# A change to a kernel

A Trainium2 kernel in Tile for eight cores. Each change is traced through the code before it is run; then its result is given, and at the end why.

## The reference

~~~python
import numpy as np
import jax
import jax.numpy as jnp
def _softmax(x, axis=-1):
    return jax.nn.softmax(x, axis=axis)
def _gelu(x):
    return jax.nn.gelu(x, approximate=True)
def _silu(x):
    return jax.nn.silu(x)
def _sigmoid(x):
    return jax.nn.sigmoid(x)
def _layernorm(x, axis=-1, eps=1e-05):
    m = jnp.mean(x, axis=axis, keepdims=True)
    v = jnp.var(x, axis=axis, keepdims=True)
    return (x - m) / jnp.sqrt(v + eps)
def _scatter_add(tgt, idx, src, axis=0):
    return tgt.at[idx].add(src)
def _segment_sum(src, seg, n):
    return jax.ops.segment_sum(src, seg, n)
kernel_name = 'mk_adj_ffn_d1_adj_r2_ceccd5'
def setup_float32(seed: int=0):
    np.random.seed(seed)
    _w = jnp.asarray
    def _rec_inputs():
        import jax
        import jax.numpy as jnp
        _gk = jax.random.key(0)
        x = -0.0002928 + 1 * jax.random.normal(jax.random.fold_in(_gk, 1), (16, 512, 128), jnp.float32)
        _a = jax.random.bernoulli(jax.random.fold_in(_gk, 2), 0.03125, (16, 512, 512))
        _a = jnp.logical_or(_a, jnp.swapaxes(_a, -1, -2))
        _a = jnp.logical_or(_a, jnp.eye(512, dtype=bool))
        _af = _a.astype(jnp.float32)
        _af = _af * jax.random.uniform(jax.random.fold_in(_gk, 3), (16, 512, 512), jnp.float32, 0.05, 1)
        adj = _af
        return (x, adj)
    x, adj = _rec_inputs()
    def _L0_gnn_setup():
        import jax, jax.numpy as jnp
        import numpy as np
        key = jax.random.key(0)
        k1, k2, k3, k4 = jax.random.split(key, 4)
        B, N, F_in, F_out = (8, 1024, 128, 128)
        x = jax.random.normal(k1, (B, N, F_in), dtype=jnp.float32)
        adj = jax.random.uniform(k2, (B, N, N), dtype=jnp.float32)
        stdv = 1.0 / np.sqrt(F_out)
        weight = jax.random.uniform(k3, (F_in, F_out), dtype=jnp.float32, minval=-stdv, maxval=stdv)
        bias = jax.random.uniform(k4, (F_out,), dtype=jnp.float32, minval=-stdv, maxval=stdv)
        return {'x': x, 'adj': adj, 'weight': weight, 'bias': bias}
    _L0_gnn_all = _L0_gnn_setup()
    _L0_gnn_in = {k: v for k, v in _L0_gnn_all.items() if k in ('weight', 'bias')}
    del _L0_gnn_all
    def _L0_ffn_setup():
        import jax, jax.numpy as jnp
        import numpy as np
        TOP_K = 2
        LN_EPS = 1e-05
        key = jax.random.key(0)
        ks = jax.random.split(key, 8)
        B, S, D, E, H = (16, 512, 128, 8, 512)
        x = jax.random.normal(ks[0], (B, S, D), dtype=jnp.float32)
        Wr = jax.random.normal(ks[1], (D, E), dtype=jnp.float32) * 0.1
        br = jnp.zeros((E,), dtype=jnp.float32)
        ln_g = jnp.ones((E, D), dtype=jnp.float32)
        ln_b = jnp.zeros((E, D), dtype=jnp.float32)
        W1 = jax.random.normal(ks[2], (E, D, H), dtype=jnp.float32) * (1.0 / np.sqrt(D))
        b1 = jnp.zeros((E, H), dtype=jnp.float32)
        W2 = jax.random.normal(ks[3], (E, H, D), dtype=jnp.float32) * (1.0 / np.sqrt(H))
        b2 = jnp.zeros((E, D), dtype=jnp.float32)
        return {'x': x, 'Wr': Wr, 'br': br, 'ln_g': ln_g, 'ln_b': ln_b, 'W1': W1, 'b1': b1, 'W2': W2, 'b2': b2}
    _L0_ffn_all = _L0_ffn_setup()
    _L0_ffn_in = {k: v for k, v in _L0_ffn_all.items() if k in ('Wr', 'br', 'ln_g', 'ln_b', 'W1', 'b1', 'W2', 'b2')}
    del _L0_ffn_all
    return {'x': x, 'adj': adj, 'L0_gnn_weight': _L0_gnn_in['weight'], 'L0_gnn_bias': _L0_gnn_in['bias'], 'L0_ffn_Wr': _L0_ffn_in['Wr'], 'L0_ffn_br': _L0_ffn_in['br'], 'L0_ffn_ln_g': _L0_ffn_in['ln_g'], 'L0_ffn_ln_b': _L0_ffn_in['ln_b'], 'L0_ffn_W1': _L0_ffn_in['W1'], 'L0_ffn_b1': _L0_ffn_in['b1'], 'L0_ffn_W2': _L0_ffn_in['W2'], 'L0_ffn_b2': _L0_ffn_in['b2']}
def reference_float32(x, adj, L0_gnn_weight, L0_gnn_bias, L0_ffn_Wr, L0_ffn_br, L0_ffn_ln_g, L0_ffn_ln_b, L0_ffn_W1, L0_ffn_b1, L0_ffn_W2, L0_ffn_b2):
    import jax
    import jax.numpy as jnp
    def _L0_gnn_ref(x, adj, weight, bias):
        import jax, jax.numpy as jnp
        import numpy as np
        support = jnp.einsum('bni,io->bno', x, weight)
        out = jnp.einsum('bnm,bmo->bno', adj, support)
        return out + bias
    def _L0_ffn_ref(x, Wr, br, ln_g, ln_b, W1, b1, W2, b2):
        import jax, jax.numpy as jnp
        import numpy as np
        TOP_K = 2
        LN_EPS = 1e-05
        B, S, D = x.shape
        N = B * S
        xt = x.reshape(N, D)
        logits = xt @ Wr + br
        probs = jax.nn.softmax(logits, axis=-1)
        top_p, top_idx = jax.lax.top_k(probs, TOP_K)
        weights = top_p / top_p.sum(axis=-1, keepdims=True)
        mu = xt.mean(axis=-1, keepdims=True)
        var = ((xt - mu) ** 2).mean(axis=-1, keepdims=True)
        xn = (xt - mu) * jax.lax.rsqrt(var + LN_EPS)
        xe = xn[None, :, :] * ln_g[:, None, :] + ln_b[:, None, :]
        h = jax.nn.gelu(jnp.einsum('end,edh->enh', xe, W1) + b1[:, None, :], approximate=False)
        y = jnp.einsum('enh,ehd->end', h, W2) + b2[:, None, :]
        y_tok = jnp.transpose(y, (1, 0, 2))
        sel = jnp.take_along_axis(y_tok, top_idx[:, :, None], axis=1)
        out = (weights[:, :, None] * sel).sum(axis=1)
        return out.reshape(B, S, D)
    x = x + _L0_gnn_ref(_layernorm(x, axis=-1), adj, L0_gnn_weight, L0_gnn_bias)
    x = x + _L0_ffn_ref(_layernorm(x, axis=-1), L0_ffn_Wr, L0_ffn_br, L0_ffn_ln_g, L0_ffn_ln_b, L0_ffn_W1, L0_ffn_b1, L0_ffn_W2, L0_ffn_b2)
    return x
_drawn_inputs = setup_float32
def setup_float32(seed=0):
    import zlib
    import numpy as np
    out = dict(_drawn_inputs(seed))
    spreads = {'L0_ffn_br': (0.0, 0.1),
     'L0_ffn_ln_g': (1.0, 0.2),
     'L0_ffn_ln_b': (0.0, 0.355),
     'L0_ffn_b1': (0.0, 0.357),
     'L0_ffn_b2': (0.0, 0.1)}
    factors = {}
    for name, (base, spread) in spreads.items():
        noise = np.random.default_rng([zlib.crc32(name.encode()), seed]).standard_normal(out[name].shape)
        drawn = base * np.exp(spread * noise) if base else spread * noise
        out[name] = jnp.asarray(drawn.astype(out[name].dtype))
    for name, factor in factors.items():
        out[name] = (out[name] * factor).astype(out[name].dtype)
    return out
def setup_inputs():
    return {k: jnp.asarray(v).astype(jnp.bfloat16) for k, v in setup_float32(0).items()}
def reference(**inputs):
    out = reference_float32(**{k: v.astype(jnp.float32) for k, v in inputs.items()})
    return jax.tree.map(lambda v: v.astype(jnp.bfloat16), out)
~~~

## The kernel

This version passes the check below.

~~~python
import contextlib
import ml_dtypes
import numpy as np
import concourse.bass as bass
import concourse.tile as tile
from concourse import mybir
from concourse.replica_groups import get_cc_xor_peer_info
BF = mybir.dt.bfloat16
F32 = mybir.dt.float32
ALU = mybir.AluOpType
ACTF = mybir.ActivationFunctionType
ENG = mybir.EngineType
EPS = 1e-5
E, D, H, NT, NB = 8, 128, 512, 4, 2
def input_shard_spec():
    ax = ("core_a", "core_b", "hbm")
    return {"x": (ax, None, None), "adj": (ax, None, None)}
def kernel(tc, ins, outs):
    nc = tc.nc
    ins = {k: v[tuple(slice(None) for _ in v.shape)] for k, v in ins.items()}
    x, adj, out = ins["x"], ins["adj"], outs[0][:, :, :]
    c_np = np.zeros((128, 256), dtype=np.float32)
    c_np[:, :128] = np.eye(128)
    c_np[:, 128:] = np.eye(128)
    c_np[127, 128:] = -1.0
    c_np[:, 255] = 0.0
    c_d = nc.inline_tensor(c_np.astype(ml_dtypes.bfloat16), name="const_c")
    with contextlib.ExitStack() as st:
        cp = st.enter_context(tc.sbuf_pool(name="cp", bufs=1))
        wk = st.enter_context(tc.sbuf_pool(name="wk", bufs=2))
        hp = st.enter_context(tc.sbuf_pool(name="hp", bufs=4))
        psX = st.enter_context(tc.psum_pool(name="psX", bufs=1))
        psZ = st.enter_context(tc.psum_pool(name="psZ", bufs=1))
        psH = st.enter_context(tc.psum_pool(name="psH", bufs=2))
        psY = st.enter_context(tc.psum_pool(name="psY", bufs=2))
        def T(name, shape, dt=BF):
            return cp.tile(shape, dt, name=name)
        xA = [T(f"xA{b}", [128, NT, D]) for b in range(NB)]
        xB1, xb1, biasb = T("xB1", [128, NT, D]), T("xb1", [128, NT, D], F32), T("biasb", [128, D])
        xb0 = T("xb0", [128, NT, D], F32)
        b1s, selb = T("b1s", [E, H]), T("selb", [E, E, 128])
        adjT = [T(f"adjT{b}", [128, NT, 512]) for b in range(NB)]
        xT = [T(f"xT{b}", [128, 1, 512]) for b in range(NB)]
        W, Wr, WT = T("W", [128, D]), T("Wr", [128, E]), T("WT", [128, D])
        cst_c = T("cst_c", [128, 256])
        ident, Mc = cst_c[:, 0:128], cst_c[:, 128:256]
        pack, packT = T("pack", [128, 128]), T("packT", [128, 33])
        brb = T("brb", [128, E])
        W1, W2 = T("W1", [128, E, H]), T("W2", [128, E, NT, D])
        b1z, B32 = T("b1z", [128, E, H]), T("B32", [NT * E, NT, D])
        L, W1f = T("L", [128, E, 128]), T("W1f", [128, E, NT, D])
        wwh, wwl, cst = T("wwh", [128, E]), T("wwl", [128, E]), T("cst", [128, 16], F32)
        ones = T("ones", [128, 512])
        epst = T("epst", [128, 2], F32)
        xn0 = [T(f"xn0_{b}", [128, NT, D]) for b in range(NB)]
        xn = [T(f"xn{b}", [128, NT, D]) for b in range(NB)]
        zT = [T(f"zT{b}", [128, NT, 128]) for b in range(NB)]
        xnT = [T(f"xnT{b}", [128, 512]) for b in range(NB)]
        G = [T(f"G{b}", [128, NT, E], F32) for b in range(NB)]
        Gb = [T(f"Gb{b}", [128, NT, E]) for b in range(NB)]
        GT = [T(f"GT{b}", [NT * E, 128]) for b in range(NB)]
        acc = [T(f"acc{b}", [128, NT, D], F32) for b in range(NB)]
        pieces = [(0, 0, 4), (1, 0, 2), (1, 2, 2)]
        fin = [T(f"fin{i}", [128, n, D]) for i, (b, t0, n) in enumerate(pieces)]
        recv = [T(f"recv{i}", [128, 7, n, D]) for i, (b, t0, n) in enumerate(pieces)]
        mv1 = [T(f"mv1_{b}", [128, NT, 2], F32) for b in range(NB)]
        mv2 = [T(f"mv2_{b}", [128, NT, 2], F32) for b in range(NB)]
        r1 = [T(f"r1_{b}", [128, NT], F32) for b in range(NB)]
        ru = [T(f"ru_{b}", [128, NT, 2], F32) for b in range(NB)]
        V, P, A, PE = nc.vector, nc.gpsimd, nc.scalar, nc.tensor
        man = tc.manual_schedule(engines={ENG.PE, ENG.Activation, ENG.DVE, ENG.Pool, ENG.SP})
        man.__enter__()
        w1v = ins["L0_ffn_W1"].rearrange("e d h -> d e h")
        w2v = ins["L0_ffn_W2"].rearrange("e (c p) d -> p e c d", c=NT)
        mhalf = T("mhalf", [128, NT, 2], F32)
        warm = T("warm", [128, 2], F32)
        x0v = x[0].rearrange("(t p) d -> p t d", p=128)
        P.memset(pack[:], 0.0)
        V.memset(epst[:, 0:1], EPS)
        V.memset(epst[:, 1:2], EPS * EPS)
        V.memset(ones[:].bitcast(F32), float(np.array([0x3F803F80], np.uint32).view(np.float32)[0]))
        nc.sync.dma_start(out=xA[0][:, 0:2], in_=x0v[:, 0:2])
        nc.scalar.dma_start(out=xA[0][:, 2:4], in_=x0v[:, 2:4])
        nc.sync.dma_start_transpose(out=adjT[0][:, :, 0:256], in_=adj[0][0:256])
        nc.scalar.dma_start(out=cst_c[:], in_=c_d[:])
        A.activation(warm[:], epst[:], ACTF.Abs_reciprocal_sqrt)
        P.dma_start(out=pack[0:8], in_=ins["L0_ffn_ln_g"][:, :])
        P.dma_start(out=pack[8:16], in_=ins["L0_ffn_ln_b"][:, :])
        P.dma_start(out=pack[32:33], in_=ins["L0_gnn_bias"][None, :])
        P.dma_start(out=b1s[:], in_=ins["L0_ffn_b1"][:, :])
        P.dma_start(out=biasb[:], in_=ins["L0_gnn_bias"][None, :].broadcast_to([128, D]))
        nc.sync.dma_start_transpose(out=adjT[0][:, :, 256:512], in_=adj[0][256:512])
        nc.scalar.dma_start(out=W1[:, 0:1], in_=w1v[:, 0:1])
        nc.scalar.dma_start(out=W[:], in_=ins["L0_gnn_weight"][:, :])
        P.dma_start(out=Wr[:], in_=ins["L0_ffn_Wr"][:, :])
        nc.sync.dma_start_transpose(out=xT[0][:], in_=x[0])
        nc.sync.dma_start(out=W1[:, 1:2], in_=w1v[:, 1:2])
        nc.sync.dma_start(out=W1[:, 2:4], in_=w1v[:, 2:4])
        nc.sync.dma_start(out=W2[:, 0:2], in_=w2v[:, 0:2])
        nc.sync.dma_start(out=xA[1][:], in_=x[1].rearrange("(t p) d -> p t d", p=128))
        nc.sync.dma_start_transpose(out=adjT[1][:], in_=adj[1])
        nc.sync.dma_start(out=W1[:, 4:6], in_=w1v[:, 4:6])
        nc.sync.dma_start_transpose(out=xT[1][:], in_=x[1])
        nc.sync.dma_start(out=W2[:, 2:4], in_=w2v[:, 2:4])
        nc.sync.dma_start(out=xB1[:], in_=x[1].rearrange("(p t) d -> p t d", t=NT))
        nc.sync.dma_start(out=W1[:, 6:8], in_=w1v[:, 6:8])
        nc.sync.dma_start(out=W2[:, 4:8], in_=w2v[:, 4:8])
        P.dma_start(out=brb[:], in_=ins["L0_ffn_br"][None, :].broadcast_to([128, E]))
        V.memset(mhalf[:], -0.5)
        V.memset(selb[:].bitcast(F32), 0.0)
        for b in range(NB):
            V.memset(xn[b][:, :, 127:128], 1.0)
        def junk(n, cols=512):
            jp = psY.tile([128, 512], F32, name="jp", tag="py")
            for _ in range(n):
                PE.matmul(jp[:, 0:cols], lhsT=ones[:, 0:128], rhs=ones[:, 0:cols], start=True, stop=True)
        def bn(mv, src, ts):
            s6 = wk.tile([128, NT, 6], F32, name="s6")
            for t in ts:
                V.bn_stats(s6[:, t], src(t))
            for t in ts:
                V.bn_aggr(mv[:, t], s6[:, t])
        def ln1_apply(b, eng, ts=range(NT)):
            for t in ts:
                eng.tensor_scalar(xn0[b][:, t], xA[b][:, t], mv1[b][:, t, 0:1], r1[b][:, t : t + 1],
                                  op0=ALU.subtract, op1=ALU.mult)
        def adj_cols(b, m, t0, nt):
            if b == 0:
                return adjT[0][:, m, t0 * 128 : (t0 + nt) * 128]
            return adjT[b][:, m, :].rearrange("p (q t) -> p t q", t=NT)[:, t0 : t0 + nt]
        def x_cols(b):
            if b == 0:
                return xT[0][:, 0, :].rearrange("p (t q) -> p t q", t=NT)
            return xT[b][:, 0, :].rearrange("p (q t) -> p t q", t=NT)
        def lg_mm(b, lg):
            xTv = x_cols(b)
            for t in range(NT):
                PE.matmul(lg[:, t], lhsT=zT[b][:, t], rhs=wwh[:], start=True, stop=False)
                PE.matmul(lg[:, t], lhsT=zT[b][:, t], rhs=wwl[:], start=False, stop=False)
                PE.matmul(lg[:, t], lhsT=xTv[:, t], rhs=Wr[:], start=False, stop=True)
        def ln2_apply(b, src, ts):
            for t in ts:
                V.tensor_scalar(xn[b][:, t, 0:127], src(t)[:, 0:127], mv2[b][:, t, 0:1], ru[b][:, t, 1:2],
                                op0=ALU.subtract, op1=ALU.mult)
        def xn_tr(b, tp, ts):
            for k, t in enumerate(ts):
                PE.transpose(tp[:, k * 128 : (k + 1) * 128], xn[b][:, t, :], ident)
        def routing(b, lg):
            sh = [128, NT, E]
            rl, t1, rl2, rl3, rl4 = (wk.tile(sh, F32, name=f"rl{k}") for k in range(5))
            V.tensor_tensor(rl[:], lg[:], cst[:, 8:16].unsqueeze(1).broadcast_to(sh), op=ALU.add)
            V.tensor_tensor(t1[:], cst[:, 0:8].unsqueeze(1).broadcast_to(sh), mv2[b][:, :, 0:1].broadcast_to(sh), op=ALU.mult)
            yield
            V.tensor_tensor(rl2[:], rl[:], t1[:], op=ALU.subtract)
            yield
            V.tensor_tensor(rl3[:], rl2[:], ru[b][:, :, 0:1].broadcast_to(sh), op=ALU.mult)
            yield
            V.tensor_tensor(rl4[:], rl3[:], brb[:].unsqueeze(1).broadcast_to(sh), op=ALU.add)
            yield
            m8 = wk.tile([128, NT, 8], F32, name="m8")
            for t in range(NT):
                V.max(m8[:, t], rl4[:, t])
            yield
            d12, th = wk.tile([128, NT, 1], F32, name="d12"), wk.tile([128, NT, 1], F32, name="th")
            V.tensor_tensor(d12[:], m8[:, :, 0:1], m8[:, :, 1:2], op=ALU.subtract)
            e1, e2, ep, em, eh, g0 = (wk.tile(sh, F32, name=f"e{k}") for k in range(6))
            for k, ek in ((0, e1), (1, e2)):
                V.tensor_tensor(ek[:], rl4[:], m8[:, :, k : k + 1].broadcast_to(sh), op=ALU.is_equal)
            yield
            A.activation(th[:], d12[:], ACTF.Tanh, scale=0.5)
            V.tensor_tensor(ep[:], e1[:], e2[:], op=ALU.add)
            V.tensor_tensor(em[:], e1[:], e2[:], op=ALU.subtract)
            yield
            V.tensor_scalar(eh[:], ep[:], 1.0, 0.5, op0=ALU.min, op1=ALU.mult)
            V.scalar_tensor_tensor(g0[:], em[:], 0.5, th[:].broadcast_to(sh), op0=ALU.mult, op1=ALU.mult)
            yield
            V.tensor_tensor(G[b][:], g0[:], eh[:], op=ALU.add)
            V.tensor_tensor(Gb[b][:], g0[:], eh[:], op=ALU.add)
        def gate_T(b):
            gtp = psX.tile([NT * E, 128], BF, name="gtp", tag="px")
            PE.transpose(gtp[:], Gb[b][:].rearrange("p t e -> p (t e)"), ident)
            V.tensor_copy(GT[b][:], gtp[:])
        def b2_acc(b):
            b2p = psX.tile([128, NT, D], F32, name="b2p", tag="px")
            PE.matmul(b2p[:], lhsT=GT[b][:], rhs=B32[:], start=True, stop=True)
            V.tensor_tensor(acc[b][:], b2p[:], acc[b][:], op=ALU.add)
        def fold_mm(e, pool=None, tag="py"):
            ps = (pool or psY).tile([128, H], F32, name="fps", tag=tag)
            PE.matmul(ps[:], lhsT=L[:, e, :], rhs=W1[:, e, :], start=True, stop=(e >= 4))
            if e < 4:
                PE.matmul(ps[:], lhsT=selb[:, e, :], rhs=b1s[:], start=False, stop=True)
            return ps
        def fold_ev(e, eng, ps):
            wf = W1f[:, e].rearrange("p c q -> p (c q)")
            if e >= 4:
                V.tensor_tensor(wf, ps[:], b1z[:, e], op=ALU.add)
            else:
                (A.copy if eng is A else V.tensor_copy)(wf, ps[:])
        def mk_L(e, k):
            P.tensor_tensor(L[:, e : e + k], Mc.unsqueeze(1).broadcast_to([128, k, 128]),
                            packT[:, e : e + k].unsqueeze(2).broadcast_to([128, k, 128]), op=ALU.mult)
            P.tensor_copy(L[:, e : e + k, 127], packT[:, 8 + e : 8 + e + k])
        hs = {}
        def Hs(b, e, g):
            hps = psH.tile([128, NT, 256], F32, name="hps", tag="ph")
            for c in range(NT):
                PE.matmul(hps[:, c], lhsT=W1f[:, e, c], rhs=xnT[b][:, g * 256 : (g + 1) * 256], start=True, stop=True)
            h = hp.tile([128, NT, 256], BF, name="h")
            A.activation(h[:], hps[:], ACTF.Gelu)
            hs[b, e, g] = h
        def Ys(b, e, g, pool=None, tag="py"):
            h = hs.pop((b, e, g))
            yp = (pool or psY).tile([128, 2, D], F32, name="yp", tag=tag)
            for t in range(2):
                for c in range(NT):
                    PE.matmul(yp[:, t], lhsT=h[:, c, t * 128 : (t + 1) * 128], rhs=W2[:, e, c],
                              start=(c == 0), stop=(c == NT - 1))
            return yp
        def comb(b, e, g, yp):
            for t in range(2):
                tt = 2 * g + t
                if e == E - 1:
                    dst = fin[0][:, tt] if b == 0 else fin[1 + g][:, t]
                else:
                    dst = acc[b][:, tt]
                base = acc[b][:, tt]
                V.scalar_tensor_tensor(dst, yp[:, t], G[b][:, tt, e : e + 1], base, op0=ALU.mult, op1=ALU.add)
        steps = [(0, e, g) for g in range(2) for e in range(4)]
        steps += [(0, e, g) for e in range(4, E) for g in range(2)]
        steps += [(1, e, g) for g in range(2) for e in range(E)]
        for g in range(2):
            bn(mv1[0], lambda t: xA[0][:, t], (2 * g, 2 * g + 1))
            A.activation(r1[0][:, 2 * g : 2 * g + 2], mv1[0][:, 2 * g : 2 * g + 2, 1], ACTF.Abs_reciprocal_sqrt, bias=epst[:, 0:1])
        ln1_apply(0, V)
        junk(8)
        V.tensor_copy(selb[:, :, 127], ident[0:E, 0:E])
        pkT = psX.tile([128, 128], BF, name="pkT", tag="px")
        wtp = psZ.tile([128, 128], BF, name="wtp", tag="pz")
        PE.transpose(pkT[:], pack[:], ident)
        A.copy(packT[:], pkT[:, 0:33])
        mk_L(0, 1)
        def xb_add(b, xv, t0, nt):
            xb = (xb0, xb1)[b]
            P.tensor_tensor(xb[:, t0 : t0 + nt], xv[:, t0 : t0 + nt], biasb[:].unsqueeze(1).broadcast_to([128, nt, D]), op=ALU.add)
        xb_add(0, xA[0], 0, 2)
        mk_L(1, 1)
        xb_add(0, xA[0], 2, 2)
        mk_L(2, 2)
        zps = [psH.tile([128, NT, 256], F32, name=f"zp{g}", tag="ph") for g in range(2)]
        gps = [psX.tile([128, NT, D], F32, name="gp", tag="px"), psZ.tile([128, NT, D], F32, name="gp1", tag="pz")]
        def z_mm(g):
            for m in range(NT):
                PE.matmul(zps[g][:, 0], lhsT=xn0[0][:, m], rhs=adj_cols(0, m, 2 * g, 2), start=(m == 0), stop=(m == NT - 1))
            A.copy(zT[0][:, 2 * g : 2 * g + 2], zps[g][:, 0].rearrange("p (t q) -> p t q", q=128))
        def gnn0(g):
            for t in range(2):
                PE.matmul(gps[g][:, t], lhsT=zT[0][:, 2 * g + t], rhs=W[:], start=True, stop=True)
            V.tensor_tensor(acc[0][:, 2 * g : 2 * g + 2], gps[g][:, 0:2], xb0[:, 2 * g : 2 * g + 2], op=ALU.add)
        gsrc = lambda t: acc[0][:, t]
        def u_of(ts, k, c):
            A.activation(ru[0][:, ts[0] : ts[1] + 1, k], mv2[0][:, ts[0] : ts[1] + 1, 1], ACTF.Abs_reciprocal_sqrt,
                         bias=epst[:, k : k + 1], scale=c)
        z_mm(0)
        f0 = fold_mm(0)
        fold_ev(0, A, f0)
        gnn0(0)
        z_mm(1)
        PE.transpose(wtp[:], W[:], ident)
        A.copy(WT[:], wtp[:])
        wwp = psY.tile([128, 32], F32, name="wwp", tag="py")
        bn(mv2[0], gsrc, (0, 1))
        u_of((0, 1), 1, 1.0 + EPS)
        u_of((0, 1), 0, 1.0)
        A.activation(warm[:], epst[:], ACTF.Gelu)
        gnn0(1)
        f1 = fold_mm(1)
        PE.matmul(wwp[:, 0:8], lhsT=WT[:], rhs=Wr[:], start=True, stop=True)
        PE.matmul(wwp[:, 8:16], lhsT=ones[:, 0:128], rhs=Wr[:], start=True, stop=True)
        PE.matmul(wwp[:, 16:24], lhsT=packT[:, 32:33].broadcast_to([128, 128]), rhs=Wr[:], start=True, stop=True)
        ln2_apply(0, gsrc, (0, 1))
        s6h = wk.tile([128, 2, 6], F32, name="s6h")
        for t in range(2):
            V.bn_stats(s6h[:, t], acc[0][:, 2 + t])
        tp0 = psH.tile([128, 256], BF, name="tp0", tag="ph")
        f2 = fold_mm(2, psX, "px")
        xn_tr(0, tp0, (0, 1))
        V.tensor_copy(xnT[0][:, 0:256], tp0[:])
        for t in range(2):
            V.bn_aggr(mv2[0][:, 2 + t], s6h[:, t])
        V.tensor_copy(wwh[:], wwp[:, 0:8])
        V.tensor_copy(cst[:], wwp[:, 8:24])
        vv0 = wk.tile([128, 2, 2], F32, name="vv0")
        P.tensor_scalar(vv0[:, :, 1], mv2[0][:, 2:4, 1], 1.0 + EPS, EPS * EPS, op0=ALU.mult, op1=ALU.add)
        P.tensor_scalar(vv0[:, :, 0], mv2[0][:, 2:4, 1], EPS, None, op0=ALU.add)
        P.tensor_tensor(ru[0][:, 2:4], vv0[:], mhalf[:, 0:2], op=ALU.pow)
        Hs(*steps[0])
        lg0 = psY.tile([128, NT, E], F32, name="lg", tag="py")
        fold_ev(1, V, f1)
        V.tensor_tensor(wwl[:], wwp[:, 0:8], wwh[:], op=ALU.subtract)
        lg_mm(0, lg0)
        rt = routing(0, lg0)
        Hs(*steps[1])
        f3 = fold_mm(3, psZ, "pz")
        fold_ev(2, V, f2)
        next(rt)
        next(rt)
        Hs(*steps[2])
        fold_ev(3, V, f3)
        mk_L(4, 2)
        mk_L(6, 2)
        P.memset(b1z[:, 4:8].bitcast(F32), 0.0)
        nc.sync.dma_start(out=b1z[127:128, 4:8], in_=ins["L0_ffn_b1"][None, 4:8, :])
        P.memset(B32[:].bitcast(F32), 0.0)
        for t in range(NT):
            nc.sync.dma_start(out=B32[8 * t : 8 * t + 8, t], in_=ins["L0_ffn_b2"][:, :])
        yps = [Ys(*steps[0])]
        ln2_apply(0, gsrc, (2, 3))
        tp1 = psX.tile([128, 256], BF, name="tp1", tag="px")
        xn_tr(0, tp1, (2, 3))
        next(rt)
        s6b = wk.tile([128, NT, 6], F32, name="s6b")
        V.bn_stats(s6b[:, 0], xA[1][:, 0])
        next(rt)
        V.tensor_copy(xnT[0][:, 256:512], tp1[:])
        Hs(*steps[3])
        yps.append(Ys(*steps[1]))
        for k in range(3):
            next(rt)
            V.bn_stats(s6b[:, 1 + k], xA[1][:, 1 + k])
        next(rt, None)
        V.bn_aggr(mv1[1][:, 0], s6b[:, 0])
        V.bn_aggr(mv1[1][:, 1], s6b[:, 1])
        next(rt, None)
        V.bn_aggr(mv1[1][:, 2], s6b[:, 2])
        V.bn_aggr(mv1[1][:, 3], s6b[:, 3])
        for _ in rt:
            pass
        for i in range(2):
            comb(*steps[i], yps[i])
        s1 = {}
        def weave(i):
            fm = {4: (4, psX, "px"), 5: (5, psZ, "pz"), 6: (6, psX, "px"), 10: (7, psZ, "pz")}.get(i)
            if fm:
                s1["f", fm[0]] = fold_mm(*fm)
            if i == 2:
                ve = wk.tile([128, NT], F32, name="ve")
                P.tensor_scalar(ve[:], mv1[1][:, :, 1], EPS, None, op0=ALU.add)
                P.tensor_tensor(r1[1][:], ve[:], mhalf[:, :, 0], op=ALU.pow)
                ln1_apply(1, P)
            if i == 4:
                fold_ev(4, V, s1["f", 4])
            if i == 5:
                fold_ev(5, V, s1["f", 5])
            if i == 6:
                fold_ev(6, V, s1["f", 6])
                xb_add(1, xB1, 0, NT)
            if i in (6, 7):
                if i == 6:
                    s1["zp"] = psZ.tile([128, NT, 128], F32, name="zp1", tag="pz")
                for m in ((0, 1) if i == 6 else (2, 3)):
                    PE.matmul(s1["zp"][:], lhsT=xn0[1][:, m], rhs=adj_cols(1, m, 0, NT), start=(m == 0), stop=(m == NT - 1))
                if i == 7:
                    A.copy(zT[1][:], s1["zp"][:])
            if i == 8:
                gp = psX.tile([128, NT, D], F32, name="gp", tag="px")
                for t in range(NT):
                    PE.matmul(gp[:, t], lhsT=zT[1][:, t], rhs=W[:], start=True, stop=True)
                s1["lg"] = psZ.tile([128, NT, E], F32, name="lg1", tag="pz")
                lg_mm(1, s1["lg"])
                V.tensor_tensor(acc[1][:], gp[:], xb1[:], op=ALU.add)
                bn(mv2[1], lambda t: acc[1][:, t], range(NT))
                vv = wk.tile([128, NT, 2], F32, name="vv")
                P.tensor_scalar(vv[:, :, 1], mv2[1][:, :, 1], 1.0 + EPS, EPS * EPS, op0=ALU.mult, op1=ALU.add)
                P.tensor_tensor(ru[1][:, :, 1], vv[:, :, 1], mhalf[:, :, 1], op=ALU.pow)
                P.tensor_scalar(vv[:, :, 0], mv2[1][:, :, 1], EPS, None, op0=ALU.add)
                P.tensor_tensor(ru[1][:, :, 0], vv[:, :, 0], mhalf[:, :, 0], op=ALU.pow)
            if i == 9:
                s1["rt"] = routing(1, s1["lg"][:])
                next(s1["rt"])
            if i in (10, 11, 14, 15):
                t = {10: 0, 11: 1, 14: 2, 15: 3}[i]
                ln2_apply(1, lambda t: acc[1][:, t], (t,))
            if i == 10:
                fold_ev(7, V, s1["f", 7])
            if i in (12, 16):
                g = i // 16
                tp = psZ.tile([128, 256], BF, name=f"tp1{g}", tag="pz")
                xn_tr(1, tp, (2 * g, 2 * g + 1))
                V.tensor_copy(xnT[1][:, g * 256 : (g + 1) * 256], tp[:])
            if i == 10:
                for k in range(3):
                    P.memset(recv[k][:].bitcast(F32), 0.0)
            if 10 <= i <= 14:
                next(s1["rt"], None)
            if i == 15:
                for _ in s1["rt"]:
                    pass
            if i == 10:
                gate_T(0)
            if i == 11:
                b2_acc(0)
            if i == 18:
                gate_T(1)
            if i == 19:
                b2_acc(1)
        n = len(steps)
        for i in range(2, n):
            if i + 2 < n:
                Hs(*steps[i + 2])
            yp = Ys(*steps[i], *{2: (psX, "px"), 3: (psZ, "pz")}.get(i, ()))
            comb(*steps[i], yp)
            weave(i)
        man.__exit__(None, None, None)
        ov = [out.rearrange("(r b) (t p) d -> b p r t d", b=NB, t=NT)[0], out.rearrange("(r b) (p t) d -> b p r t d", b=NB, t=NT)[1]]
        with tc.collective(replica_groups=[list(range(8))], shared_outs=[r[:] for r in recv], sems=3) as cc:
            for i, (b, t0, nt) in enumerate(pieces):
                for arm in tc.SwitchCoreId([ENG.Pool], n=512):
                    rank = arm.logical % 8
                    if rank != 0:
                        peer = get_cc_xor_peer_info(arm.logical, rank, node_id_4=arm.node_id_4)
                        cc.remote_dma(recv[i][:, rank - 1], fin[i][:], remote_sem=cc.sems[i], pid=peer.peer_pid,
                                      routing_id=peer.peer_routing_id, dma_engine_mask=peer.peer_dma_mask)
                    else:
                        tot = 0
                        cc.wait_entry_barrier(synchronizes=[recv[i][:]])
                        for r in range(1, 8):
                            pr = get_cc_xor_peer_info(arm.logical, r, node_id_4=arm.node_id_4)
                            tot += bin(pr.peer_dma_mask).count("1")
                        cc.wait_inc(cc.sems[i], tot, acquire=[recv[i][:]])
                nc.sync.dma_start(out=ov[b][:, 0, t0 : t0 + nt, :], in_=fin[i][:])
                if b == 0:
                    for r in range(1, 8):
                        nc.sync.dma_start(out=ov[b][:, r], in_=recv[i][:, r - 1])
                else:
                    nc.sync.dma_start(out=ov[b][:, 1:8, t0 : t0 + nt, :].rearrange("p r t d -> p r (t d)"),
                                      in_=recv[i][:].rearrange("p r t d -> p r (t d)"))
~~~

## The check

Each version is built for the chip and then run in the instruction-level simulator with its race detector on. The run must end, and the outputs must be finite and agree with the reference within bounds. A version can fail by a data race, a semaphore race, a deadlock, NaN or inf, wrong values, a read of memory that it has not written, or a refusal by the build. The simulator fills memory that was never written with NaN and refuses most reads of bytes that still belong to an earlier tile. Tile gives a tile its slot at its first write; tiles of one tag take their slots in the order in which the code first writes them, while other ready work may be reordered; a deadlock over slots is found when the kernel is built.

## Change 1, to the kernel above

~~~diff
--- before.py
+++ after.py
@@ -38,13 +38,13 @@
         xA = [T(f"xA{b}", [128, NT, D]) for b in range(NB)]
         xB1, xb1, biasb = T("xB1", [128, NT, D]), T("xb1", [128, NT, D], F32), T("biasb", [128, D])
         xb0 = T("xb0", [128, NT, D], F32)
-        b1s, selb = T("b1s", [E, H]), T("selb", [E, E, 128])
+        b1s, selb = T("b1s", [E, H]), T("selb", [E, 2, 128])
         adjT = [T(f"adjT{b}", [128, NT, 512]) for b in range(NB)]
         xT = [T(f"xT{b}", [128, 1, 512]) for b in range(NB)]
-        W, Wr, WT = T("W", [128, D]), T("Wr", [128, E]), T("WT", [128, D])
+        W, Wr, WT = T("W", [128, D]), T("Wr", [128, E]), T("WT", [128, 2 * D])
         cst_c = T("cst_c", [128, 256])
         ident, Mc = cst_c[:, 0:128], cst_c[:, 128:256]
-        pack, packT = T("pack", [128, 128]), T("packT", [128, 33])
+        pack, packT = T("pack", [128, 128]), T("packT", [128, 16])
         brb = T("brb", [128, E])
         W1, W2 = T("W1", [128, E, H]), T("W2", [128, E, NT, D])
         b1z, B32 = T("b1z", [128, E, H]), T("B32", [NT * E, NT, D])
@@ -86,16 +86,22 @@
         A.activation(warm[:], epst[:], ACTF.Abs_reciprocal_sqrt)
         P.dma_start(out=pack[0:8], in_=ins["L0_ffn_ln_g"][:, :])
         P.dma_start(out=pack[8:16], in_=ins["L0_ffn_ln_b"][:, :])
-        P.dma_start(out=pack[32:33], in_=ins["L0_gnn_bias"][None, :])
+        P.dma_start(out=biasb[:], in_=ins["L0_gnn_bias"][None, :].broadcast_to([128, D]))
         P.dma_start(out=b1s[:], in_=ins["L0_ffn_b1"][:, :])
-        P.dma_start(out=biasb[:], in_=ins["L0_gnn_bias"][None, :].broadcast_to([128, D]))
+        nc.sync.dma_start(out=W[:], in_=ins["L0_gnn_weight"][:, :])
         nc.sync.dma_start_transpose(out=adjT[0][:, :, 256:512], in_=adj[0][256:512])
         nc.scalar.dma_start(out=W1[:, 0:1], in_=w1v[:, 0:1])
-        nc.scalar.dma_start(out=W[:], in_=ins["L0_gnn_weight"][:, :])
         P.dma_start(out=Wr[:], in_=ins["L0_ffn_Wr"][:, :])
+        P.memset(b1z[:, 4:8].bitcast(F32), 0.0)
+        V.memset(mhalf[:], -0.5)
+        V.memset(selb[:].bitcast(F32), 0.0)
+        for b in range(NB):
+            V.memset(xn[b][:, :, 127:128], 1.0)
+        V.memset(b1z[:, 2:4].bitcast(F32), 0.0)
         nc.sync.dma_start_transpose(out=xT[0][:], in_=x[0])
         nc.sync.dma_start(out=W1[:, 1:2], in_=w1v[:, 1:2])
         nc.sync.dma_start(out=W1[:, 2:4], in_=w1v[:, 2:4])
+        nc.sync.dma_start(out=b1z[127:128, 2:8], in_=ins["L0_ffn_b1"][None, 2:8, :])
         nc.sync.dma_start(out=W2[:, 0:2], in_=w2v[:, 0:2])
         nc.sync.dma_start(out=xA[1][:], in_=x[1].rearrange("(t p) d -> p t d", p=128))
         nc.sync.dma_start_transpose(out=adjT[1][:], in_=adj[1])
@@ -106,10 +112,6 @@
         nc.sync.dma_start(out=W1[:, 6:8], in_=w1v[:, 6:8])
         nc.sync.dma_start(out=W2[:, 4:8], in_=w2v[:, 4:8])
         P.dma_start(out=brb[:], in_=ins["L0_ffn_br"][None, :].broadcast_to([128, E]))
-        V.memset(mhalf[:], -0.5)
-        V.memset(selb[:].bitcast(F32), 0.0)
-        for b in range(NB):
-            V.memset(xn[b][:, :, 127:128], 1.0)
         def junk(n, cols=512):
             jp = psY.tile([128, 512], F32, name="jp", tag="py")
             for _ in range(n):
@@ -177,7 +179,7 @@
             V.tensor_tensor(G[b][:], g0[:], eh[:], op=ALU.add)
             V.tensor_tensor(Gb[b][:], g0[:], eh[:], op=ALU.add)
         def gate_T(b):
-            gtp = psX.tile([NT * E, 128], BF, name="gtp", tag="px")
+            gtp = psZ.tile([NT * E, 128], BF, name="gtp", tag="pz")
             PE.transpose(gtp[:], Gb[b][:].rearrange("p t e -> p (t e)"), ident)
             V.tensor_copy(GT[b][:], gtp[:])
         def b2_acc(b):
@@ -186,13 +188,13 @@
             V.tensor_tensor(acc[b][:], b2p[:], acc[b][:], op=ALU.add)
         def fold_mm(e, pool=None, tag="py"):
             ps = (pool or psY).tile([128, H], F32, name="fps", tag=tag)
-            PE.matmul(ps[:], lhsT=L[:, e, :], rhs=W1[:, e, :], start=True, stop=(e >= 4))
-            if e < 4:
+            PE.matmul(ps[:], lhsT=L[:, e, :], rhs=W1[:, e, :], start=True, stop=(e >= 2))
+            if e < 2:
                 PE.matmul(ps[:], lhsT=selb[:, e, :], rhs=b1s[:], start=False, stop=True)
             return ps
         def fold_ev(e, eng, ps):
             wf = W1f[:, e].rearrange("p c q -> p (c q)")
-            if e >= 4:
+            if e >= 2:
                 V.tensor_tensor(wf, ps[:], b1z[:, e], op=ALU.add)
             else:
                 (A.copy if eng is A else V.tensor_copy)(wf, ps[:])
@@ -206,7 +208,11 @@
             for c in range(NT):
                 PE.matmul(hps[:, c], lhsT=W1f[:, e, c], rhs=xnT[b][:, g * 256 : (g + 1) * 256], start=True, stop=True)
             h = hp.tile([128, NT, 256], BF, name="h")
-            A.activation(h[:], hps[:], ACTF.Gelu)
+            if (b, e, g) == steps[-1]:
+                for t in range(2):
+                    A.activation(h[:, :, t * 128 : (t + 1) * 128], hps[:, :, t * 128 : (t + 1) * 128], ACTF.Gelu)
+            else:
+                A.activation(h[:], hps[:], ACTF.Gelu)
             hs[b, e, g] = h
         def Ys(b, e, g, pool=None, tag="py"):
             h = hs.pop((b, e, g))
@@ -233,11 +239,11 @@
             A.activation(r1[0][:, 2 * g : 2 * g + 2], mv1[0][:, 2 * g : 2 * g + 2, 1], ACTF.Abs_reciprocal_sqrt, bias=epst[:, 0:1])
         ln1_apply(0, V)
         junk(8)
-        V.tensor_copy(selb[:, :, 127], ident[0:E, 0:E])
+        V.tensor_copy(selb[:, :, 127], ident[0:E, 0:2])
         pkT = psX.tile([128, 128], BF, name="pkT", tag="px")
-        wtp = psZ.tile([128, 128], BF, name="wtp", tag="pz")
+        wtp = psZ.tile([128, 256], BF, name="wtp", tag="pz")
         PE.transpose(pkT[:], pack[:], ident)
-        A.copy(packT[:], pkT[:, 0:33])
+        A.copy(packT[:], pkT[:, 0:16])
         mk_L(0, 1)
         def xb_add(b, xv, t0, nt):
             xb = (xb0, xb1)[b]
@@ -247,7 +253,7 @@
         xb_add(0, xA[0], 2, 2)
         mk_L(2, 2)
         zps = [psH.tile([128, NT, 256], F32, name=f"zp{g}", tag="ph") for g in range(2)]
-        gps = [psX.tile([128, NT, D], F32, name="gp", tag="px"), psZ.tile([128, NT, D], F32, name="gp1", tag="pz")]
+        gps = [psX.tile([128, NT, D], F32, name="gp", tag="px")]
         def z_mm(g):
             for m in range(NT):
                 PE.matmul(zps[g][:, 0], lhsT=xn0[0][:, m], rhs=adj_cols(0, m, 2 * g, 2), start=(m == 0), stop=(m == NT - 1))
@@ -265,26 +271,28 @@
         fold_ev(0, A, f0)
         gnn0(0)
         z_mm(1)
-        PE.transpose(wtp[:], W[:], ident)
+        PE.transpose(wtp[:, 0:128], W[:], ident)
+        PE.transpose(wtp[:, 128:256], biasb[:], ident)
         A.copy(WT[:], wtp[:])
         wwp = psY.tile([128, 32], F32, name="wwp", tag="py")
         bn(mv2[0], gsrc, (0, 1))
         u_of((0, 1), 1, 1.0 + EPS)
         u_of((0, 1), 0, 1.0)
         A.activation(warm[:], epst[:], ACTF.Gelu)
+        gps.append(psZ.tile([128, NT, D], F32, name="gp1", tag="pz"))
         gnn0(1)
         f1 = fold_mm(1)
-        PE.matmul(wwp[:, 0:8], lhsT=WT[:], rhs=Wr[:], start=True, stop=True)
+        PE.matmul(wwp[:, 0:8], lhsT=WT[:, 0:128], rhs=Wr[:], start=True, stop=True)
         PE.matmul(wwp[:, 8:16], lhsT=ones[:, 0:128], rhs=Wr[:], start=True, stop=True)
-        PE.matmul(wwp[:, 16:24], lhsT=packT[:, 32:33].broadcast_to([128, 128]), rhs=Wr[:], start=True, stop=True)
+        PE.matmul(wwp[:, 16:24], lhsT=WT[:, 128:256], rhs=Wr[:], start=True, stop=True)
         ln2_apply(0, gsrc, (0, 1))
         s6h = wk.tile([128, 2, 6], F32, name="s6h")
         for t in range(2):
             V.bn_stats(s6h[:, t], acc[0][:, 2 + t])
         tp0 = psH.tile([128, 256], BF, name="tp0", tag="ph")
-        f2 = fold_mm(2, psX, "px")
         xn_tr(0, tp0, (0, 1))
         V.tensor_copy(xnT[0][:, 0:256], tp0[:])
+        f2 = fold_mm(2, psX, "px")
         for t in range(2):
             V.bn_aggr(mv2[0][:, 2 + t], s6h[:, t])
         V.tensor_copy(wwh[:], wwp[:, 0:8])
@@ -293,14 +301,14 @@
         P.tensor_scalar(vv0[:, :, 1], mv2[0][:, 2:4, 1], 1.0 + EPS, EPS * EPS, op0=ALU.mult, op1=ALU.add)
         P.tensor_scalar(vv0[:, :, 0], mv2[0][:, 2:4, 1], EPS, None, op0=ALU.add)
         P.tensor_tensor(ru[0][:, 2:4], vv0[:], mhalf[:, 0:2], op=ALU.pow)
+        fold_ev(1, A, f1)
         Hs(*steps[0])
         lg0 = psY.tile([128, NT, E], F32, name="lg", tag="py")
-        fold_ev(1, V, f1)
         V.tensor_tensor(wwl[:], wwp[:, 0:8], wwh[:], op=ALU.subtract)
         lg_mm(0, lg0)
         rt = routing(0, lg0)
+        f3 = fold_mm(3, psZ, "pz")
         Hs(*steps[1])
-        f3 = fold_mm(3, psZ, "pz")
         fold_ev(2, V, f2)
         next(rt)
         next(rt)
@@ -308,8 +316,6 @@
         fold_ev(3, V, f3)
         mk_L(4, 2)
         mk_L(6, 2)
-        P.memset(b1z[:, 4:8].bitcast(F32), 0.0)
-        nc.sync.dma_start(out=b1z[127:128, 4:8], in_=ins["L0_ffn_b1"][None, 4:8, :])
         P.memset(B32[:].bitcast(F32), 0.0)
         for t in range(NT):
             nc.sync.dma_start(out=B32[8 * t : 8 * t + 8, t], in_=ins["L0_ffn_b2"][:, :])
@@ -339,7 +345,7 @@
             comb(*steps[i], yps[i])
         s1 = {}
         def weave(i):
-            fm = {4: (4, psX, "px"), 5: (5, psZ, "pz"), 6: (6, psX, "px"), 10: (7, psZ, "pz")}.get(i)
+            fm = {4: (4, psX, "px"), 5: (5, psZ, "pz"), 6: (6, psX, "px"), 9: (7, psX, "px")}.get(i)
             if fm:
                 s1["f", fm[0]] = fold_mm(*fm)
             if i == 2:
@@ -380,7 +386,7 @@
             if i in (10, 11, 14, 15):
                 t = {10: 0, 11: 1, 14: 2, 15: 3}[i]
                 ln2_apply(1, lambda t: acc[1][:, t], (t,))
-            if i == 10:
+            if i == 9:
                 fold_ev(7, V, s1["f", 7])
             if i in (12, 16):
                 g = i // 16
@@ -397,7 +403,7 @@
                     pass
             if i == 10:
                 gate_T(0)
-            if i == 11:
+            if i == 12:
                 b2_acc(0)
             if i == 18:
                 gate_T(1)
~~~

### Trace

1. The diff, in order.
   - `selb` goes from [8,8,128] to [8,2,128]. `WT` goes from [128,128] to [128,256]. `packT` goes from 33 to 16 columns.
   - The bias DMA into `pack[32:33]` goes. The `biasb` DMA moves up on Pool. The `W` DMA moves from the ACT queue to SP.
   - `b1z` memsets move to the top (Pool 4:8, Vector 2:4), and one SP DMA fills row 127, experts 2:8. `mhalf`, `selb` and `xn` memsets move earlier.
   - `gate_T` goes from psX/"px" to psZ/"pz".
   - `fold_mm`/`fold_ev` split at 2 instead of 4.
   - `Hs` splits the last Gelu in two.
   - The `selb` column copy reads `ident[0:E, 0:2]`. `wtp` becomes [128,256] and gains a transpose of `biasb`.
   - `gp1` is declared later. `wwp` columns 16:24 take `WT[:, 128:256]`.
   - `f2` moves after `xn_tr`. `fold_ev(1)` goes to ScalarE before `Hs(*steps[0])`. `f3` moves before `Hs(*steps[1])`.
   - The late `b1z` memset and DMA go.
   - `f7` moves from weave(10)/pz to weave(9)/px, with its evacuation. `b2_acc(0)` moves from 11 to 12.

2. Does the smaller `selb` still serve every reader? `selb[:, :, 127]` is [8,2] and `ident[0:8, 0:2]` is [8,2], so selb[k,e,127] = 1 where k = e. Readers are `selb[:, e, :]` under `if e < 2`, so e = 0 and 1 only. The Vector memset of zero precedes the column copy in Vector's order, and Tile adds the dependency. The bitcast halves 128 columns to 64 words. This closes.

3. Does `packT` with 16 columns cover its reads? `mk_L` reads `e : e + k` and `8 + e : 8 + e + k`. The largest call is `mk_L(6, 2)`, which reads 6:8 and 14:16. The former reader of column 32 now reads `WT`. `P.memset(pack[:], 0.0)` still defines rows 16..127 for the transpose. Closed.

4. Is the gnn-bias product the same? Row p of `biasb` is the bias, so its transpose has bias[d] at [d, p] for each p. The old operand was bias[d] broadcast over 128 columns. These are equal, both bf16. `wtp` is 512 bytes per partition, inside one 2 KiB bank. The second transpose clears has_written bits of that bank, but the Trainium skill's PSUM page says only bits are cleared, not data, so columns 0:128 survive. The outputs are even in length and 4-byte aligned. `A.copy(WT[:], wtp[:])` follows both and matches [128,256]. The two readers take 0:128 and 128:256. `biasb` is filled by a Pool DMA that the transpose waits on through Tile.

5. Is every `b1z` byte that is read also written? Readers are `b1z[:, e]` for e = 2..7. `V.memset(b1z[:, 2:4]...)` and `P.memset(b1z[:, 4:8]...)` cover all of them. The DMA into `b1z[127:128, 2:8]` takes source `[None, 2:8, :]`, shape [1,6,512] on both sides. It overlaps both memsets and so waits for two engines. Can that block SP for ever? The Pool memset stands behind DMAs that need only the `pack` memset, and the Vector memset behind plain memsets. Neither waits on SP. Experts 0 and 1 are never read from `b1z`.

6. Is the value for experts 2 and 3 kept? Formerly `selb` added b1[e] to partition 127 in PSUM; now `V.tensor_tensor(wf, ps[:], b1z[:, e], op=ALU.add)` adds it there and zero elsewhere. One input is PSUM and the other SBUF, which stays within the limit of one PSUM tensor input on VectorE. The matmul now has `stop=(e >= 2)`, and the selector matmul comes only for e = 0, 1, so each group closes once.

7. Do the py slots (two) still turn over? First writes run `jp`, `f0`, `f1`, `wwp`, `lg0`: `fold_mm(1)` writes before `wwp` does. `f1` takes `jp`'s slot, `wwp` takes `f0`'s after `fold_ev(0, A, f0)`, and `lg0` needs `f1` or `wwp` read. The read of `f1` is now `fold_ev(1, A, f1)`, ahead of the first real Gelu on ScalarE. It waits only for the `f1` matmuls, which PE has issued before. `lg_mm` then waits for `wwh` and `wwl`, whose inputs in `wwp` PE wrote long before. No cycle.

8. Do the early px, pz and ph orders hold? For ph: zp0, zp1, tp0, hps0. `tp0` waits for the ScalarE copy of zp0, hps0 for that of zp1, hps1 for the Vector copy out of `tp0`.
   - px: pkT, gp, f2, tp1. `f2` now follows `xn_tr` on PE. It needs `gp` read in `gnn0(0)`, earlier on Vector. `tp1` needs `fold_ev(2, V, f2)`, which precedes `ln2_apply(0, gsrc, (2, 3))` on Vector, and that in turn feeds `tp1`.
   - pz: wtp, gp1, f3. `gp1` waits for `A.copy(WT[:], wtp[:])`. `f3` waits for the add in `gnn0(1)`. Declaring `gp1` later does not change its first write; `gps[1]` exists before `gnn0(1)` uses it.
   - `Hs(*steps[1])` needs W1f of expert 1, written by the ScalarE copy before Gelu 0.

9. Late px and pz by hand.
   - px: f4 (weave 4), f6 (6), gp (8), f7 (9), b2p (12), b2p (19). `f7` needs `gp` read: `V.tensor_tensor(acc[1][:], gp[:], xb1[:], op=ALU.add)` is in weave(8). `b2p` at 12 needs `fold_ev(7, ...)`, Vector, weave(9).
   - pz: f5 (5), zp1 (6), lg1 (8), gtp (10), tp (12), tp (16), gtp (18). The question is whether `lg1` is free when `gtp` is written. Its only read is the `rl` add, before the first `yield`, and `next(s1["rt"])` runs it at i = 9. `gtp` is copied to `GT[0]` in weave(10), ahead of the weave(12) transposes. The copy at 16 frees the second `tp` for `gtp` at 18.
   - At weave(9), `fm` sets `s1["f", 7]` before `if i == 9: fold_ev(7, ...)`. On Vector the routing ops come first and need nothing from `f7`. Each wait points to earlier issued work.

10. Is W1f of expert 7 ready, and `b2_acc(0)` in time? steps[14] = (0,7,0), whose `Hs` runs at i = 12, after weave(9). `b2_acc(0)` in weave(12) follows comb of steps[12] = (0,6,0). The combs of steps 13, 14 and 15 follow it; 14 and 15 read `acc[0]` into `fin[0]`. The b2 term is therefore included once. `GT[0]` comes from weave(10).

11. The split Gelu: `steps` is assigned before the first `Hs` call, so `steps[-1]` = (1,7,1) resolves. Two calls write h[:, :, 0:128] and h[:, :, 128:256] from equal slices of `hps`, with all 1024 columns covered. `Ys` reads `h[:, c, t * 128 : ...]` from the matching half. ScalarE may read PSUM, and Tile orders it after the four matmuls.

12. The remaining moves: `mhalf` is created above its earlier memset. `xn` column 127 is set before any `xn_tr`, and `ln2_apply` writes only 0:127. `W` on SP is an ordinary load, and Tile waits for it at `wtp` and `gnn0`. `WT` grows by 256 bytes while `selb` shrinks by 1536, so SBUF does not fill. The output and collective section is untouched.

13. No fault was found. The riskiest access is `gtp` taking the single pz bank from `lg1` at i = 10; it is closed by `next(s1["rt"])` at i = 9, whose first add is the only reader of `lg1`. The next is the early `b1z` DMA, closed by its dependence on two memsets that wait for nothing on SP. The forecast is a pass, with leftover risk in slot timing under the builder.

Verdict before the run: it passes the check (chance of passing: 90 in 100).

### Result

The version passed the check.

## Why change 1 passed

A near version gave wrong values:

~~~text
AssertionError: relative error 4.230515e-02 > 2e-2
assert 0.04230514535197944 < 0.02
~~~

From that version to this one:

~~~diff
--- before.py
+++ after.py
@@ -94,4 +94,9 @@
         P.dma_start(out=Wr[:], in_=ins["L0_ffn_Wr"][:, :])
         P.memset(b1z[:, 4:8].bitcast(F32), 0.0)
+        V.memset(mhalf[:], -0.5)
+        V.memset(selb[:].bitcast(F32), 0.0)
+        for b in range(NB):
+            V.memset(xn[b][:, :, 127:128], 1.0)
+        V.memset(b1z[:, 2:4].bitcast(F32), 0.0)
         nc.sync.dma_start_transpose(out=xT[0][:], in_=x[0])
         nc.sync.dma_start(out=W1[:, 1:2], in_=w1v[:, 1:2])
@@ -108,9 +113,4 @@
         nc.sync.dma_start(out=W2[:, 4:8], in_=w2v[:, 4:8])
         P.dma_start(out=brb[:], in_=ins["L0_ffn_br"][None, :].broadcast_to([128, E]))
-        V.memset(mhalf[:], -0.5)
-        V.memset(selb[:].bitcast(F32), 0.0)
-        V.memset(b1z[:, 2:4].bitcast(F32), 0.0)
-        for b in range(NB):
-            V.memset(xn[b][:, :, 127:128], 1.0)
         def junk(n, cols=512):
             jp = psY.tile([128, 512], F32, name="jp", tag="py")
@@ -254,5 +254,5 @@
         mk_L(2, 2)
         zps = [psH.tile([128, NT, 256], F32, name=f"zp{g}", tag="ph") for g in range(2)]
-        gps = [psX.tile([128, NT, D], F32, name="gp", tag="px"), psZ.tile([128, NT, D], F32, name="gp1", tag="pz")]
+        gps = [psX.tile([128, NT, D], F32, name="gp", tag="px")]
         def z_mm(g):
             for m in range(NT):
@@ -280,4 +280,5 @@
         u_of((0, 1), 0, 1.0)
         A.activation(warm[:], epst[:], ACTF.Gelu)
+        gps.append(psZ.tile([128, NT, D], F32, name="gp1", tag="pz"))
         gnn0(1)
         f1 = fold_mm(1)
~~~

The change could most easily break at row 127 of `b1z` for experts 2 and 3. That row now carries their `b1`: `fold_mm` adds it through `selb` only `if e < 2`, and `fold_ev` adds `b1z[:, e]` for `e >= 2`. Two writers overlap there: `V.memset(b1z[:, 2:4].bitcast(F32), 0.0)` and `nc.sync.dma_start(out=b1z[127:128, 2:8], in_=ins["L0_ffn_b1"][None, 2:8, :])`. Tile orders overlapping writes as the code lists them, so the later one stays.

Here the memset precedes the DMA. In the near version it stood after the `brb` DMA, below the load of `b1z`. The row was zeroed after it had been filled, and experts 2 and 3 lost `b1`. Experts 4 to 7 kept theirs, because the Pool memset of 4:8 already stood first. All accesses were ordered and written, so no race or NaN appeared; the run shows only `relative error 4.230515e-02 > 2e-2`.

The deciding rule comes from the code's order and Tile's write-after-write tracking. The message names no buffer, but no other moved line changes which value is read: `mhalf`, `selb` and `xn` keep their final bytes. The move of `gp1` shifts only a `tile()` call, not its first write.

On a chip. No chip run of this version is shown, and a pass in the simulator leaves that open.

The trace in hindsight. The forecast was right. Step 5 decided it: the DMA "overlaps both memsets and so waits for two engines". Step 6 then confirms the value for experts 2 and 3.

Step 5 tested that order only for a hang and did not ask which write stays last. Step 13 likewise calls `gtp` riskiest and closes `b1z` as a wait question.

Step 1 is false in "`b1z` memsets move to the top (Pool 4:8, Vector 2:4)": only the Pool memset of 4:8 moved; the Vector memset of 2:4 is new.

The recounts of slots, `steps[14]` = (0,7,0), 512 bytes, and 256 against 1536 bytes hold. The pass settles the doubt about slot timing under the builder.

To carry over. When a zero fill and a DMA into part of the same tile are moved or widened, check for every slice that the fill stands before the DMA in the code: Tile keeps the listed order, so a late fill silently erases the loaded values.
